# Expert-weight prefetch reordered on the SP DMA queue, and warm-up matmuls added on TensorE ahead of the tile loop

A Trainium2 kernel in raw Bass, reviewed for correctness before it was run.

## The reference

~~~python
import numpy as np
import jax
import jax.numpy as jnp
def _softmax(x, axis=-1):
    return jax.nn.softmax(x, axis=axis)
def _gelu(x):
    return jax.nn.gelu(x, approximate=True)
def _silu(x):
    return jax.nn.silu(x)
def _sigmoid(x):
    return jax.nn.sigmoid(x)
def _layernorm(x, axis=-1, eps=1e-05):
    m = jnp.mean(x, axis=axis, keepdims=True)
    v = jnp.var(x, axis=axis, keepdims=True)
    return (x - m) / jnp.sqrt(v + eps)
def _scatter_add(tgt, idx, src, axis=0):
    return tgt.at[idx].add(src)
def _segment_sum(src, seg, n):
    return jax.ops.segment_sum(src, seg, n)
kernel_name = 'mk_adaln_ffn_d1_seqx_r4_f331c0'
def setup_inputs(seed: int=0):
    np.random.seed(seed)
    _w = jnp.asarray
    def _rec_inputs():
        import jax
        import jax.numpy as jnp
        _rk = jax.random.key(seed)
        x = -7.109e-05 + 0.9999 * jax.random.normal(jax.random.fold_in(_rk, 1), (16, 256, 256), jnp.float32)
        _lenS = 256 - jax.random.randint(jax.random.fold_in(_rk, 7), (16,), 0, max(1, 256 // 4) + 1, jnp.int32)
        _lenS2 = 256 - jax.random.randint(jax.random.fold_in(_rk, 8), (16,), 0, max(1, 256 // 4) + 1, jnp.int32)
        cond_1024 = 0.00386106 + 1.00199 * jax.random.normal(jax.random.fold_in(_rk, 11), (16, 256), jnp.float32)
        return (x, cond_1024)
    x, cond_1024 = _rec_inputs()
    def _L0_cond_setup():
        import jax, jax.numpy as jnp
        import numpy as np
        import math
        IN_F = 256
        OUT_F = 256
        B = 16
        L = 1024
        key = jax.random.key(seed)
        k1, k2, k3 = jax.random.split(key, 3)
        Efou = jax.random.normal(k1, (B, L, IN_F), dtype=jnp.float32)
        y = jax.random.normal(k2, (B, IN_F), dtype=jnp.float32)
        weight = jax.random.normal(k3, (1, OUT_F, IN_F, 1), dtype=jnp.float32)
        return {'Efou': Efou, 'y': y, 'weight': weight}
    _L0_cond_all = _L0_cond_setup()
    _L0_cond_in = {k: v for k, v in _L0_cond_all.items() if k in ('weight',)}
    del _L0_cond_all
    def _L0_ffn_setup():
        import jax, jax.numpy as jnp
        import numpy as np
        NUM_EXPERTS = 8
        TOP_K = 2
        key = jax.random.key(seed)
        ks = jax.random.split(key, 6)
        B, S, D, F = (2, 512, 256, 1024)
        E = NUM_EXPERTS
        sd = 1.0 / np.sqrt(D)
        sf = 1.0 / np.sqrt(F)
        return {'x': jax.random.normal(ks[0], (B, S, D), dtype=jnp.float32), 'gate_w': jax.random.normal(ks[1], (E, D), dtype=jnp.float32) * sd, 'w1': jax.random.uniform(ks[2], (F, E, D), dtype=jnp.float32, minval=-sd, maxval=sd), 'b1': jax.random.uniform(ks[3], (E, F), dtype=jnp.float32, minval=-sd, maxval=sd), 'w2': jax.random.uniform(ks[4], (D, E, F), dtype=jnp.float32, minval=-sf, maxval=sf), 'b2': jax.random.uniform(ks[5], (E, D), dtype=jnp.float32, minval=-sf, maxval=sf)}
    _L0_ffn_all = _L0_ffn_setup()
    _L0_ffn_in = {k: v for k, v in _L0_ffn_all.items() if k in ('gate_w', 'w1', 'b1', 'w2', 'b2')}
    del _L0_ffn_all
    return {'x': x, 'cond_1024': cond_1024, 'L0_cond_weight': _L0_cond_in['weight'], 'L0_ffn_gate_w': _L0_ffn_in['gate_w'], 'L0_ffn_w1': _L0_ffn_in['w1'], 'L0_ffn_b1': _L0_ffn_in['b1'], 'L0_ffn_w2': _L0_ffn_in['w2'], 'L0_ffn_b2': _L0_ffn_in['b2']}
def reference(x, cond_1024, L0_cond_weight, L0_ffn_gate_w, L0_ffn_w1, L0_ffn_b1, L0_ffn_w2, L0_ffn_b2):
    import jax
    import jax.numpy as jnp
    def _L0_cond_ref(Efou, y, weight):
        import jax, jax.numpy as jnp
        import numpy as np
        import math
        IN_F = 256
        OUT_F = 256
        B = 16
        L = 1024
        b, img_size, in_f = Efou.shape
        out_f = weight.shape[1]
        scale = 1.0 / math.sqrt(in_f)
        w = scale * weight[:, :, :, 0] * y[:, None, :]
        dnorm = jax.lax.rsqrt(jnp.sum(w * w, axis=2, keepdims=True) + 1e-08)
        w = w * dnorm
        E = Efou.reshape(b, in_f, img_size)
        x = jnp.einsum('boi,bil->bol', w, E)
        return x.reshape(b, img_size, out_f)
    def _L0_ffn_ref(x, gate_w, w1, b1, w2, b2):
        import jax, jax.numpy as jnp
        import numpy as np
        NUM_EXPERTS = 8
        TOP_K = 2
        logits = jnp.einsum('bsd,ed->bse', x, gate_w)
        probs = jax.nn.softmax(logits, axis=-1)
        topk_probs, topk_idx = jax.lax.top_k(probs, TOP_K)
        oh = jax.nn.one_hot(topk_idx, NUM_EXPERTS, dtype=x.dtype)
        h = jnp.einsum('bsd,fed,bske->bskf', x, w1, oh)
        h = h + jnp.take(b1, topk_idx, axis=0)
        h = jax.nn.gelu(h)
        y = jnp.einsum('bskf,def,bske->bskd', h, w2, oh)
        y = y + jnp.take(b2, topk_idx, axis=0)
        out = jnp.sum(y * topk_probs[..., None], axis=-2)
        return out
    x = x + _L0_ffn_ref(_L0_cond_ref(x, cond_1024, L0_cond_weight), L0_ffn_gate_w, L0_ffn_w1, L0_ffn_b1, L0_ffn_w2, L0_ffn_b2)
    return x
_drawn_inputs = setup_inputs
def setup_inputs(seed=0):
    import zlib
    import numpy as np
    out = dict(_drawn_inputs(seed))
    spreads = {}
    factors = {'L0_ffn_b1': 8.0, 'L0_ffn_b2': 6.725}
    for name, (base, spread) in spreads.items():
        noise = np.random.default_rng([zlib.crc32(name.encode()), seed]).standard_normal(out[name].shape)
        drawn = base * np.exp(spread * noise) if base else spread * noise
        out[name] = jnp.asarray(drawn.astype(out[name].dtype))
    for name, factor in factors.items():
        out[name] = (out[name] * factor).astype(out[name].dtype)
    return out
~~~

## The kernel before

This version passed the check below.

Parts that the change does not touch are left out, as marked.

~~~python
from contextlib import ExitStack
import concourse.bass as bass
from concourse import mybir
P = 128
ALU = mybir.AluOpType
ACT = mybir.ActivationFunctionType
AX = mybir.AxisListType
F32 = mybir.dt.float32
F16 = mybir.dt.float16
BF16 = mybir.dt.bfloat16
I32 = mybir.dt.int32
F16_MAX = 65504.0
VERY_LOW = -3.0e38
def moe_kernel(nc, x, x_t, y_t, cond_w_t, gate_w_t, w1, b1, w2, b2, out):
    B, S, D = x.shape
    E = gate_w_t.shape[2]
    F = w1.shape[3]
    IC = S // P
    DC = D // P
    FC = F // P
    T = B * S
    Q = T // P
    TOP = 2
    SUB = 2
    N = SUB * P
    TILES = (TOP * T + E * (N - 1)) // N
    SURE = TOP * T // N
    U = TILES * SUB
    UX = U + 2 * SUB
    ROW = D + E
    W1C = DC * F
    WC = W1C + FC * D
    PIECES = 4
    POOL_PIECES = 3
    GROUP = 4
    NG = B // GROUP
    PAIRS = B // 2
    POOL_PAIRS = 6
    BF = 512 // N
    BANKS = FC // BF
    GW = 32
    COND_SCALE = 1.0 / float(S) ** 0.5
    with ExitStack() as ctx:
        def sb(name, shape, dt):
            return ctx.enter_context(nc.sbuf_tensor(name, shape, dt))
        def sem(name):
            return ctx.enter_context(nc.semaphore(name))
        w_hi = sb("w_hi", [P, E * WC], F16)
        w_lo = sb("w_lo", [P, E * WC], BF16)
        xt_sb = w_hi[:, E // 2 * WC:].bitcast(F32).rearrange("p (c b i) -> p c b i", c=DC, b=B)
        x_sb = w_lo[:, E // 2 * WC:].bitcast(F32).rearrange("p (c b l) -> p c b l", c=IC, b=B)
        HOTS = E // 2 * WC
        J = TOP * Q
        def hots(start, n):
            return w_hi[:, HOTS + J * start:HOTS + J * (start + n)].rearrange("p (j n) -> p j n", n=n)
        tokens_hot, lo_hot = hots(0, U), hots(U, P)
        stage = sb("stage", [P, PIECES, WC // PIECES], F32)
        x_rows = sb("x_rows", [P, 2, SUB, ROW], F32)
        x_hi = sb("x_hi", [P, DC, N], F16)
        x_lo = sb("x_lo", [P, DC, N], BF16)
        gates = sb("gates", [P, 2, SUB, 1], F32)
        act_h = sb("act_h", [P, BANKS, BF * N], F32)
        h_area = sb("h_area", [P, 2 * IC * 2 * ROW], F32)
        h_hi = h_area[:, 0:F * SUB // 2].bitcast(F16).rearrange("p (f n) -> p f n", n=N)
        h_lo = h_area[:, F * SUB // 2:F * SUB].bitcast(BF16).rearrange("p (f n) -> p f n", n=N)
        y_sum = sb("y_sum", [P, SUB, D], F32)
        y_out = sb("y_out", [P, 2, SUB, D], F32)
        gather_at = sb("gather_at", [P, 2, SUB], I32)
        scatter_at = sb("scatter_at", [P, 2, SUB], I32)
        b1_sb = sb("b1_sb", [P, E * FC], F32)
        b2_sb = sb("b2_sb", [P, E * D], F32)
        xs = act_h[:, :, :].rearrange("p (k c) n -> p k c n", k=2)
        rows_out = h_area[:, :].rearrange("p (k c j n) -> p k c j n", k=2, c=IC, j=2)
        cw = sb("cw", [P, IC, S], F32)
        cw_sq = y_out[:, 0, :, :]
        gw = sb("gw", [P, DC, GW], F32)
        gt_sb = sb("gt_sb", [P, 2, 512], F32)
        y_sb = sb("y_sb", [P, IC, B], F32)
        y_sq = sb("y_sq", [P, IC, B], F32)
        yg = sb("yg", [P, IC, B, E], F32)
        norm = sb("norm", [P, IC, B], F32)
        root = sb("root", [P, IC, B], F32)
        newton = sb("newton", [P, IC, B], F32)
        dn = sb("dn", [P, IC, B], F32)
        logits = sb("logits", [P, Q, E], F32)
        probs = sb("probs", [P, Q, E], F32)
        tmp = sb("tmp", [P, Q, E], F32)
        first = sb("first", [P, Q, E], F32)
        second = sb("second", [P, Q, E], F32)
        both = sb("both", [P, E, Q], BF16)
        top = sb("top", [P, Q], F32)
        pick = sb("pick", [P, Q], F32)
        total = sb("total", [P, Q], F32)
        g_all = sb("g_all", [P, Q, E], F32)
        upto = sb("upto", [P, E, Q], F32)
        slot_e = sb("slot_e", [P, E, Q], F32)
        count_i = sb("count_i", [P, E], I32)
        n_tiles = sb("n_tiles", [P, E], F32)
        end_tile = sb("end_tile", [P, E], F32)
        base = sb("base", [P, E], F32)
        slots = sb("slots", [P, TOP, Q], F32)
        slots_i = sb("slots_i", [P, TOP * Q], I32)
        part_i = sb("part_i", [P, 2, TOP * Q], I32)
        part_h = sb("part_h", [P, 2, TOP * Q], F16)
        empty = sb("empty", [P, U], F32)
        above = sb("above", [P, U], F32)
        gelu_first = sb("gelu_first", [P, 1], F32)
        rows_of = sb("rows_of", [P, UX], I32)
        pad_row = sb("pad_row", [P, U], F32)
        ended = x_rows[0:1, 0, :, :].rearrange("p s n -> p (s n)")[:, 0:(TILES + 1) * (E - 1)].rearrange(
            "p (t e) -> p t e", e=E - 1)
        expert_of_f = sb("expert_of_f", [1, TILES + 1], F32)
        expert_of = sb("expert_of", [1, TILES + 1], I32)
        used = sb("used", [1, 1], I32)
        ident = sb("ident", [P, P], F32)
        before = sb("before", [P, P], BF16)
        ones_bf = sb("ones_bf", [P, P], BF16)
        ones = sb("ones", [P, E], F32)
        zero_row = y_sum[:, :, :].rearrange("p s n -> p (s n)")[:, 0:ROW]
        rev = sb("rev", [P, E], F32)
        col = sb("col", [P, P], F32)
        col16 = sb("col16", [P, P], F16)
        payload = sb("payload", [P, Q], F16)
        not_first = sb("not_first", [P, E, Q], F32)
        rows_dram = nc.dram_tensor("rows_dram", [T + N, ROW], F32, kind="Internal").ap()
        bank = [ctx.enter_context(nc.psum_tensor(f"bank{i}", [P, 512], F32)) for i in range(8)]
        ps_gt = [bank[h] for h in range(2)]
        ps_g = [bank[2 + h][:, :].rearrange("p (b c j e) -> p b c j e", b=2, c=IC, j=4) for h in range(2)]
        ps_norm = bank[3][:, 0:IC * B].rearrange("p (c b) -> p c b", c=IC)
        ps_log = bank[0][:, 0:IC * B * E].rearrange("p (c n) -> p c n", c=IC)
        ps_before = bank[1][:, 0:E * Q]
        ps_count = bank[1][:, E * Q:2 * E * Q]
        ps_rows = bank[2][:, 0:U]
        ps_cond = [[bank[4 + 2 * k + c] for c in range(IC)] for k in range(2)]
        ps_h = [bank[j] for j in range(BANKS)]
        ps_xt = bank[4][:, 0:DC * N]
        ps_y = [bank[6 + m][:, 0:D] for m in range(SUB)]
        small_in = sem("small_in")
        xt_in = [sem(f"xt_in{i}") for i in range(NG)]
        x_in = [sem(f"x_in{i}") for i in range(NG)]
        b1_in = sem("b1_in")
        b2_in = sem("b2_in")
        w_in = [sem(f"w_in{i}") for i in range(PIECES)]
        gw_set = sem("gw_set")
        head_done = [sem(f"head_done{i}") for i in range(PIECES)]
        rest_done = [sem(f"rest_done{i}") for i in range(PIECES)]
        consts_ready = sem("consts_ready")
        pool_step = sem("pool_step")
        dve_step = sem("dve_step")
        sq_ready = sem("sq_ready")
        norm_done = sem("norm_done")
        norm_ready = sem("norm_ready")
        root_ready = sem("root_ready")
        gt_done = sem("gt_done")
        gt_taken = sem("gt_taken")
        g_done = sem("g_done")
        yg_ready = sem("yg_ready")
        logits_done = sem("logits_done")
        shifted_ready = sem("shifted_ready")
        exp_ready = sem("exp_ready")
        gates_ready = sem("gates_ready")
        pool_xs = sem("pool_xs")
        act_xs = sem("act_xs")
        cond_done = sem("cond_done")
        cond_out = sem("cond_out")
        gates_out = sem("gates_out")
        rows_stored = [sem(f"rows_stored{k}") for k in range(2)]
        pad_stored = sem("pad_stored")
        out_set = sem("out_set")
        both_ready = sem("both_ready")
        prefix_done = sem("prefix_done")
        gather_hots = sem("gather_hots")
        token_hots = sem("token_hots")
        place_hots = sem("place_hots")
        slots_done = sem("slots_done")
        tables_ready = sem("tables_ready")
        pool_passed = sem("pool_passed")
        picked = sem("picked")
        gathered = [sem(f"gathered{s}") for s in range(2)]
        turned = sem("turned")
        x_head = sem("x_head")
        x_ready = sem("x_ready")
        hidden = sem("hidden")
        gelu_done = sem("gelu_done")
        h_head = sem("h_head")
        h_ready = sem("h_ready")
        down_done = sem("down_done")
        y_taken = sem("y_taken")
        y_ready = sem("y_ready")
        added = sem("added")
        FIRST = E - 1
        ROUNDS = (SURE - 1 - FIRST) // 2
        LAST = FIRST + 2 * ROUNDS
        LAST_ROUNDS = (TILES - LAST) // 2
        assert LAST + 2 * LAST_ROUNDS == TILES and LAST < SURE
        block = ctx.enter_context(nc.Block())
        def piece(t, e, i):
            width = WC // PIECES
            return t[:, e * WC + i * width:e * WC + (i + 1) * width]
        def rest_of(engine, ops, e, i):
            engine.wait_ge(head_done[i], e + 1)
            ops.tensor_tensor(piece(w_lo, e, i), stage[:, i, :], piece(w_hi, e, i),
                              ALU.subtract).then_inc(rest_done[i], 1)
        @block.sync
        def _(sp):
            sp.wait_ge(gw_set, 1)
            sp.dma_start(gw[:, :, 0:E], gate_w_t.rearrange("c p e -> p c e")).then_inc(small_in, 16)
            sp.dma_start(y_sb[:, :, :], y_t.rearrange("c p b -> p c b")).then_inc(small_in, 16)
            sp.dma_start(cw[:, :, :], cond_w_t.rearrange("c p o -> p c o")).then_inc(small_in, 16)
            def samples(g):
                return slice(g * GROUP, (g + 1) * GROUP)
            def load_x(g):
                for c in range(IC):
                    sp.dma_start(x_sb[:, c, samples(g), :], x[samples(g), c * P:(c + 1) * P, :].rearrange(
                        "b p l -> p b l")).then_inc(x_in[g], 16)
            def load_w(e, k):
                src = (w1, w2)[k][e].rearrange("p a b -> p (a b)")
                n = PIECES // 2
                width = WC // PIECES
                for i in range(n):
                    if e > 0:
                        sp.wait_ge(rest_done[k * n + i], e)
                    sp.dma_start(stage[:, k * n + i, :],
                                 src[:, i * width:(i + 1) * width]).then_inc(w_in[k * n + i], 16)
            for g in range(NG):
                for c in range(DC):
                    sp.dma_start(xt_sb[:, c, samples(g), :], x_t[samples(g), c * P:(c + 1) * P, :].rearrange(
                        "b p i -> p b i")).then_inc(xt_in[g], 16)
            for g in range(NG // 2):
                load_x(g)
            load_w(0, 0)
            for g in range(NG // 2, NG):
                load_x(g)
            rows = rows_dram[0:T, :].rearrange("(b c p) l -> c p b l", b=B, c=IC)
            out_rows = out[0:T, :].rearrange("(b c p) l -> c p b l", b=B, c=IC)
            def init_out(n):
                for c in range(IC):
                    pair = slice(2 * n, 2 * n + 2)
                    sp.dma_start(out_rows[c][:, pair, :], x_sb[:, c, pair, :]).then_inc(out_set, 16)
            for n in range(PAIRS):
                sp.wait_ge(cond_out, n + 1)
                sp.wait_ge(gates_out, n + 1)
                for c in range(IC):
                    sp.dma_start(rows[c][:, 2 * n:2 * n + 2, :],
                                 rows_out[:, n % 2, c, :, :]).then_inc(rows_stored[n % 2], 16)
                if n == 0:
                    init_out(0)
                if n == 1:
                    load_w(0, 1)
                if n == 2:
                    sp.wait_ge(consts_ready, 1)
                    for m in range(SUB):
                        pad = slice(T + m * P, T + (m + 1) * P)
                        sp.dma_start(rows_dram[pad, :], zero_row).then_inc(pad_stored, 16)
                        sp.dma_start(out[pad, :], zero_row[:, 0:D]).then_inc(pad_stored, 16)
                    sp.dma_start(b1_sb[:, :], b1).then_inc(b1_in, 16)
                if n == 3:
                    load_w(1, 0)
                if n == 4 or n == 5:
                    init_out(n - 3)
            sp.wait_ge(gathered[0], 16 * SUB)
            load_w(1, 1)
            sp.dma_start(b2_sb[:, :], b2.partition_broadcast(P)).then_inc(b2_in, 16)
            for n in range(3, PAIRS):
                init_out(n)
            for e in range(2, E):
                load_w(e, 0)
                load_w(e, 1)
        @block.gpsimd
        def _(pool):
            steps = [0]
            def step(ins):
                steps[0] += 1
                ins.then_inc(pool_step, 1)
                pool.wait_ge(pool_step, steps[0])
            pool.memset(gw[:, :, :], 0.0).then_inc(gw_set, 1)
            pool.memset(ident[:, :], 0.0)
            pool.memset(ones_bf[:, :], 1.0)
            pool.memset(ones[:, :], 1.0)
            pool.memset(not_first[:, :, :], 1.0)
            step(pool.memset(zero_row, 0.0))
            pool.iota(col[:, :], [[1, P]], base=0, channel_multiplier=0,
                      allow_small_or_imprecise_dtypes=True)
            pool.iota(col16[:, :], [[1, P]], base=0, channel_multiplier=0,
                      allow_small_or_imprecise_dtypes=True)
            for h in range(2):
                samples = slice(h * B // 2, (h + 1) * B // 2)
                pool.iota(payload[:, :].rearrange("p (c b) -> p c b", c=IC)[:, :, samples],
                          [[P, IC], [S, B // 2]], base=-T // 2 if h == 0 else 1,
                          channel_multiplier=1, allow_small_or_imprecise_dtypes=True)
            pool.iota(pad_row[:, :], [[0, TILES], [P, SUB]], base=T // 2, channel_multiplier=1,
                      allow_small_or_imprecise_dtypes=True)
            pool.iota(rows_of[:, U:UX], [[0, 2], [P, SUB]], base=T, channel_multiplier=1)
            pool.iota(rev[:, :], [[-1, E]], base=E, channel_multiplier=0,
                      allow_small_or_imprecise_dtypes=True)
            pool.memset(not_first[:, :, 0:1], 0.0)
            pool.affine_select(out=ident[:, :], in_=ident[:, :], compare_op=ALU.not_equal, fill=1.0,
                               base=0, pattern=[[-1, P]], channel_multiplier=1)
            step(pool.affine_select(out=before[:, :], in_=ones_bf[:, :], compare_op=ALU.is_gt,
                                    fill=0.0, base=0, pattern=[[1, P]], channel_multiplier=-1))
            pool.memset(gates[:, :, :, :], 0.0).then_inc(consts_ready, 1)
            pool.wait_ge(small_in, 48)
            def scale_pair(n):
                if n % 2 == 0:
                    pool.wait_ge(x_in[n // 2], 16 * IC)
                if n >= 2:
                    pool.wait_ge(cond_done, n - 1)
                for k in range(2):
                    b = 2 * n + k
                    last = pool.tensor_scalar(xs[:, n % 2, 1, k * D:(k + 1) * D],
                                              x_sb[:, 1, b, :], y_sb[:, 1, b:b + 1], 1.0,
                                              ALU.mult, ALU.mult)
                last.then_inc(pool_xs, 1)
            for n in range(4):
                scale_pair(n)
            rest_of(pool, pool, 0, 0)
            rest_of(pool, pool, 0, 1)
            scale_pair(4)
            scale_pair(5)
            for k in range(TOP):
                pool.wait_ge(gather_hots, k + 1)
                hot = tokens_hot[:, k * Q:(k + 1) * Q, :]
                pool.tensor_tensor(hot, hot, payload[:, :].unsqueeze(2).to_broadcast([P, Q, U]),
                                   ALU.mult).then_inc(token_hots, 1)
            rest_of(pool, pool, 0, 2)
            def pick_rows(to, t, s):
                pool.tensor_copy(to[:, s, :], rows_of[:, bass.ds(t * SUB, SUB)]).then_inc(picked, 1)
            def numbers(ap):
                return bass.IndirectOffsetOnAxis(ap=ap.bitcast(mybir.dt.uint32), axis=0)
            def gather(s):
                for m in range(SUB):
                    pool.indirect_dma_start(
                        out=x_rows[:, s, m, :], out_offset=None, in_=rows_dram,
                        in_offset=numbers(gather_at[:, s, m:m + 1])).then_inc(gathered[s], 16)
            def carry_wait():
                pool.sem_inc(pool_passed, 1)
            pool.wait_ge(tables_ready, 1)
            for s in range(2):
                pick_rows(gather_at, s, s)
            pool.wait_ge(rows_stored[0], 16 * IC * (PAIRS // 2))
            pool.wait_ge(rows_stored[1], 16 * IC * (PAIRS // 2))
            pool.wait_ge(pad_stored, 64)
            pool.wait_ge(picked, 2)
            for s in range(2):
                gather(s)
            def tile_step(t, s, r, expert=None):
                pick_rows(scatter_at, t, s)
                pool.wait_ge(gathered[s], 16 * SUB * (r + 1))
                pool.wait_ge(x_ready, t + 1)
                pick_rows(gather_at, t + 2, s)
                pool.wait_ge(picked, 2 * t + 4)
                carry_wait()
                gather(s)
                if expert is not None:
                    for i in range(POOL_PIECES):
                        rest_of(pool, pool, expert, i)
                pool.wait_ge(y_ready, t + 1)
                if isinstance(t, int) and t == 0:
                    pool.wait_ge(out_set, 16 * IC * PAIRS)
                if not (isinstance(t, int) and t == 0):
                    pool.wait_ge(added, 16 * SUB * t)
                carry_wait()
                for m in range(SUB):
                    pool.indirect_dma_start(
                        out=out, out_offset=numbers(scatter_at[:, s, m:m + 1]),
                        in_=y_out[:, s, m, :], in_offset=None, compute_op=ALU.add,
                    ).then_inc(added, 16)
            for t in range(FIRST):
                tile_step(t, t % 2, t // 2, t + 1)
            with pool.Fori(0, ROUNDS) as r:
                for i in range(2):
                    tile_step(r * 2 + (FIRST + i), (FIRST + i) % 2, r + (FIRST + i) // 2)
            tiles = pool.value_load(used[0:1, 0:1], min_val=SURE, max_val=TILES)
            with pool.Fori(0, LAST_ROUNDS) as r:
                for i in range(2):
                    t = r * 2 + (LAST + i)
                    with pool.If(t < tiles):
                        tile_step(t, (LAST + i) % 2, r + (LAST + i) // 2)
                        pool.wait_ge(added, 16 * SUB * (t + 1))
        @block.scalar
        def _(act):
            act.wait_ge(norm_ready, 1)
            nc.scalar.activation(root[:, :, :], norm[:, :, :], ACT.Sqrt).then_inc(root_ready, 1)
            for h in range(2):
                act.wait_ge(gt_done, h + 1)
                nc.scalar.copy(gt_sb[:, h, :], ps_gt[h][:, :]).then_inc(gt_taken, 1)
            act.wait_ge(small_in, 48)
            def scale_pair(n):
                if n % 2 == 0:
                    act.wait_ge(x_in[n // 2], 16 * IC)
                if n >= 2:
# ... lines 392 to 404 left out
            g_v = g_all[:, :, :].rearrange("p (c b) e -> p c b e", c=IC)
            for n in range(PAIRS):
                k = n % 2
                pair = slice(2 * n, 2 * n + 2)
                if n + 2 < PAIRS:
                    scale_pair(n + 2)
                act.wait_ge(cond_done, n + 1)
# ... lines 412 to 444 left out
        def _(dve):
# ... lines 446 to 544 left out
            for k in range(TOP):
                q = slice(k * Q, (k + 1) * Q)
                v.tensor_tensor(lo_hot[:, q, :], col16[:, :].unsqueeze(1).to_broadcast([P, Q, P]),
                                part_h[:, 1, q].unsqueeze(2).to_broadcast([P, Q, P]),
                                ALU.is_equal).then_inc(place_hots, 1)
# ... lines 550 to 576 left out
                v.tensor_copy(gates[:, s, :, :], x_rows[:, s, :, bass.ds(D + e, 1)])
                weights_complete(0, t, e)
                dve.wait_ge(x_head, t + 1)
                v.tensor_tensor(x_lo[:, :, :].rearrange("p c n -> p (c n)"), ps_xt,
                                x_hi[:, :, :].rearrange("p c n -> p (c n)"),
                                ALU.subtract).then_inc(x_ready, 1)
            def split_h(t, j):
                if j == 0:
                    e = None
                    if isinstance(t, int):
                        e = dve.value_load(expert_of[0:1, bass.ds(t, 1)], min_val=0, max_val=E - 1)
                    weights_complete(1, t, e)
                dve.wait_ge(gelu_done, FC * t + BF * (j + 1))
                if j == 0 and not (isinstance(t, int) and t < 1):
                    dve.wait_ge(down_done, t)
                f = slice(j * BF, (j + 1) * BF)
                a = act_h[:, j, :].rearrange("p (f n) -> p f n", n=N)
                v.tensor_scalar(h_hi[:, f, :], a, F16_MAX, -F16_MAX,
                                ALU.min, ALU.max).then_inc(h_head, 1)
                dve.wait_ge(h_head, BANKS * t + j + 1)
                v.tensor_tensor(h_lo[:, f, :], a, h_hi[:, f, :], ALU.subtract).then_inc(h_ready, 1)
            def finish_y(t, s):
                e = dve.value_load(expert_of[0:1, bass.ds(t, 1)], min_val=0, max_val=E - 1)
                dve.wait_ge(down_done, t + 1)
                if isinstance(t, int) and t == 0:
                    dve.wait_ge(b2_in, 16)
                for m in range(SUB):
                    v.tensor_tensor(y_sum[:, m, :], ps_y[m], b2_sb[:, bass.ds(e * D, D)],
                                    ALU.add).then_inc(y_taken, 1)
                if not (isinstance(t, int) and t < 2):
                    dve.wait_ge(added, 16 * SUB * (t - 1))
                dve.wait_ge(y_taken, SUB * (t + 1))
                for m in range(SUB):
                    last = v.tensor_scalar(y_out[:, s, m, :], y_sum[:, m, :], gates[:, s, m, 0:1],
                                           None, ALU.mult)
                last.then_inc(y_ready, 1)
            def tile_step(t, s, expert=None):
                if expert is not None:
                    head_of(expert, 0)
                for j in range(BANKS):
                    split_h(t, j)
                    if j == 0 and expert is not None:
                        head_of(expert, 1)
                split_x(t + 1, 1 - s)
                if expert is not None:
                    head_of(expert, 2)
                    head_of(expert, 3)
                    rest_of(dve, v, expert, 3)
                finish_y(t, s)
            dve.wait_ge(tables_ready, 1)
            split_x(0, 0)
            for t in range(FIRST):
                tile_step(t, t % 2, t + 1)
            with dve.Fori(0, ROUNDS) as r:
                for i in range(2):
                    tile_step(r * 2 + (FIRST + i), (FIRST + i) % 2)
            tiles = dve.value_load(used[0:1, 0:1], min_val=SURE, max_val=TILES)
            with dve.Fori(0, LAST_ROUNDS) as r:
                for i in range(2):
                    t = r * 2 + (LAST + i)
                    with dve.If(t < tiles):
                        tile_step(t, (LAST + i) % 2)
        @block.tensor
        def _(pe):
            mm = nc.tensor.matmul
            pe.wait_ge(sq_ready, 1)
            for o in range(IC):
                for c in range(IC):
                    last = mm(ps_norm[:, o, :], cw_sq[:, c, o * P:(o + 1) * P], y_sq[:, c, :],
                              start=(c == 0), stop=(c == IC - 1))
            last.then_inc(norm_done, 1)
            for h in range(2):
                for j in range(4):
                    n = 4 * h + j
                    if n % 2 == 0:
                        pe.wait_ge(xt_in[n // 2], 16 * DC)
                    for c in range(DC):
                        last = mm(ps_gt[h][GW * j:GW * (j + 1), :], gw[:, c, :],
                                  xt_sb[:, c, 2 * n:2 * n + 2, :].rearrange("p b i -> p (b i)"),
                                  start=(c == 0), stop=(c == DC - 1))
                last.then_inc(gt_done, 1)
                if h == 0:
                    pe.wait_ge(consts_ready, 1)
                else:
                    pe.wait_ge(norm_ready, 1)
                pe.wait_ge(gt_taken, h + 1)
                for k in range(4):
                    last = nc.tensor.transpose(bank[2 + h][:, k * P:(k + 1) * P],
                                               gt_sb[:, h, k * P:(k + 1) * P], ident[:, :])
                last.then_inc(g_done, 1)
            pe.wait_ge(yg_ready, 2)
            for o in range(IC):
                for c in range(IC):
                    last = mm(ps_log[:, o, :], cw[:, c, o * P:(o + 1) * P],
                              yg[:, c, :, :].rearrange("p b e -> p (b e)"),
                              start=(c == 0), stop=(c == IC - 1))
            last.then_inc(logits_done, 1)
            def cond_pair(n):
                pe.wait_ge(act_xs, n + 1)
                if n < POOL_PAIRS:
                    pe.wait_ge(pool_xs, n + 1)
                if n >= 2:
                    pe.wait_ge(cond_out, n - 1)
                for o in range(IC):
                    for c in range(IC):
                        last = mm(ps_cond[n % 2][o][:, :], cw[:, c, o * P:(o + 1) * P],
                                  xs[:, n % 2, c, :], start=(c == 0), stop=(c == IC - 1))
                last.then_inc(cond_done, 1)
            cond_pair(0)
            cond_pair(1)
            pe.wait_ge(both_ready, 1)
            pe.wait_ge(consts_ready, 1)
            both_f = both[:, :, :].rearrange("p e q -> p (e q)")
            mm(ps_before, before[:, :], both_f, start=True, stop=True)
            mm(ps_count, ones_bf[:, :], both_f, start=True, stop=True).then_inc(prefix_done, 1)
            for n in range(2, PAIRS):
                cond_pair(n)
            for j in range(J):
                if j % Q == 0:
                    pe.wait_ge(token_hots, j // Q + 1)
                    pe.wait_ge(place_hots, j // Q + 1)
                last = mm(ps_rows, lo_hot[:, j, :], tokens_hot[:, j, :], start=(j == 0),
                          stop=(j == J - 1))
            last.then_inc(slots_done, 1)
            pe.wait_ge(tables_ready, 1)
            def turn(t, s, r):
                pe.wait_ge(gathered[s], 16 * SUB * (r + 1))
                if not (isinstance(t, int) and t < 1):
                    pe.wait_ge(x_ready, t)
                for c in range(DC):
                    for m in range(SUB):
                        last = nc.tensor.transpose(ps_xt[:, c * N + m * P:c * N + (m + 1) * P],
                                                   x_rows[:, s, m, c * P:(c + 1) * P], ident[:, :])
                last.then_inc(turned, 1)
            def up(t):
                e = pe.value_load(expert_of[0:1, bass.ds(t, 1)], min_val=0, max_val=E - 1)
                pe.wait_ge(x_ready, t + 1)
                for f in range(FC):
                    j = f // BF
                    if f % BF == 0 and not (isinstance(t, int) and t < 1):
                        pe.wait_ge(gelu_done, FC * (t - 1) + BF * (j + 1))
                    to = ps_h[j][:, f % BF * N:(f % BF + 1) * N]
                    for c in range(DC):
                        at = bass.ds(e * WC + (c * F + f * P), P)
                        mm(to, w_hi[:, at], x_hi[:, c, :], start=(c == 0), stop=False)
                        mm(to, w_hi[:, at], x_lo[:, c, :], start=False, stop=False)
                        last = mm(to, w_lo[:, at], x_hi[:, c, :], start=False, stop=(c == DC - 1))
                    if f % BF == BF - 1:
                        last.then_inc(hidden, 1)
                return e
            def down(t, e):
                if not (isinstance(t, int) and t < 1):
                    pe.wait_ge(y_taken, SUB * t)
                for f in range(FC):
                    if f % BF == 0:
                        pe.wait_ge(h_ready, BANKS * t + f // BF + 1)
                    at = bass.ds(e * WC + (W1C + f * D), D)
                    for m in range(SUB):
                        rows = slice(m * P, (m + 1) * P)
                        mm(ps_y[m], h_hi[:, f, rows], w_hi[:, at], start=(f == 0), stop=False)
                        mm(ps_y[m], h_hi[:, f, rows], w_lo[:, at], start=False, stop=False)
                        last = mm(ps_y[m], h_lo[:, f, rows], w_hi[:, at], start=False,
                                  stop=(f == FC - 1))
                last.then_inc(down_done, 1)
            def tile_step(t, s, r):
                e = up(t)
                turn(t + 1, 1 - s, r)
                down(t, e)
            turn(0, 0, 0)
            tile_step(0, 0, 0)
            with pe.Fori(0, (LAST - 1) // 2) as r:
                tile_step(r * 2 + 1, 1, r + 1)
                tile_step(r * 2 + 2, 0, r + 1)
            tiles = pe.value_load(used[0:1, 0:1], min_val=SURE, max_val=TILES)
            with pe.Fori((LAST - 1) // 2, (TILES - 1) // 2) as r:
                for i in range(2):
                    t = r * 2 + (1 + i)
                    with pe.If(t < tiles):
                        tile_step(t, 1 - i, r + 1)
def kernel(x, cond_1024, L0_cond_weight, L0_ffn_gate_w, L0_ffn_w1, L0_ffn_b1, L0_ffn_w2, L0_ffn_b2):
    import numpy as np
    import concourse.bacc as bacc
    from concourse.bass_utils import run_bass_kernel_spmd
    x = np.asarray(x)
    B, S, D = x.shape
    E, F = L0_ffn_b1.shape
    w1, w2 = np.asarray(L0_ffn_w1), np.asarray(L0_ffn_w2)
    arrays = {
        "x": x,
        "x_t": x.transpose(0, 2, 1),
        "y_t": np.asarray(cond_1024).T.reshape(S // P, P, B),
        "cond_w_t": np.asarray(L0_cond_weight)[0, :, :, 0].T.reshape(S // P, P, S),
        "gate_w_t": np.asarray(L0_ffn_gate_w).T.reshape(D // P, P, E),
        "w1": w1.transpose(1, 2, 0).reshape(E, D // P, P, F).transpose(0, 2, 1, 3),
        "b1": np.asarray(L0_ffn_b1).reshape(E, F // P, P).transpose(2, 0, 1).reshape(P, -1),
        "w2": w2.transpose(1, 2, 0).reshape(E, F // P, P, D).transpose(0, 2, 1, 3),
        "b2": np.asarray(L0_ffn_b2).reshape(-1),
    }
    nc = bacc.Bacc("TRN2", target_bir_lowering=False, num_devices=1)
    ins, aps = {}, []
    for name, a in arrays.items():
        a = np.ascontiguousarray(a)
        ins[f"in_{name}"] = a
        aps.append(nc.dram_tensor(f"in_{name}", a.shape, mybir.dt.from_np(a.dtype),
                                  kind="ExternalInput").ap())
    out = nc.dram_tensor("out", (B * S + 2 * P, D), F32, kind="ExternalOutput").ap()
    moe_kernel(nc, *aps, out)
    got = run_bass_kernel_spmd(nc, [ins], core_ids=[0]).results[0]["out"]
    return got[:B * S].reshape(B, S, D)
~~~

## The change

The SP queue now issues expert 2's w1 load between two halves of the output initialisation, and its w2 load after them, so the weight stream starts earlier. `init_out(2)` leaves the store loop for the batch after the first gather. On TensorE, `WARM` = 24 dummy matmuls of `ones_bf` against part of the finished one-hot table run into bank 5 while the first gather is in flight. They keep the array's clock up, so the first expert tile starts at full rate, and nobody reads their result.

~~~diff
--- before.py
+++ after.py
@@ -38,8 +38,9 @@
     POOL_PAIRS = 6
     BF = 512 // N
     BANKS = FC // BF
     GW = 32
+    WARM = 24
     COND_SCALE = 1.0 / float(S) ** 0.5
     with ExitStack() as ctx:
         def sb(name, shape, dt):
             return ctx.enter_context(nc.sbuf_tensor(name, shape, dt))
@@ -255,16 +256,20 @@
                         sp.dma_start(out[pad, :], zero_row[:, 0:D]).then_inc(pad_stored, 16)
                     sp.dma_start(b1_sb[:, :], b1).then_inc(b1_in, 16)
                 if n == 3:
                     load_w(1, 0)
-                if n == 4 or n == 5:
-                    init_out(n - 3)
+                if n == 4:
+                    init_out(1)
             sp.wait_ge(gathered[0], 16 * SUB)
             load_w(1, 1)
             sp.dma_start(b2_sb[:, :], b2.partition_broadcast(P)).then_inc(b2_in, 16)
-            for n in range(3, PAIRS):
+            for n in range(2, PAIRS // 2 + 1):
                 init_out(n)
-            for e in range(2, E):
+            load_w(2, 0)
+            for n in range(PAIRS // 2 + 1, PAIRS):
+                init_out(n)
+            load_w(2, 1)
+            for e in range(3, E):
                 load_w(e, 0)
                 load_w(e, 1)
         @block.gpsimd
         def _(pool):
@@ -698,8 +703,11 @@
                 last = mm(ps_rows, lo_hot[:, j, :], tokens_hot[:, j, :], start=(j == 0),
                           stop=(j == J - 1))
             last.then_inc(slots_done, 1)
             pe.wait_ge(tables_ready, 1)
+            idle = lo_hot[:, 0:4, :].rearrange("p j n -> p (j n)")
+            for i in range(WARM):
+                mm(bank[5][:, :], ones_bf[:, :], idle, start=(i == 0), stop=(i == WARM - 1))
             def turn(t, s, r):
                 pe.wait_ge(gathered[s], 16 * SUB * (r + 1))
                 if not (isinstance(t, int) and t < 1):
                     pe.wait_ge(x_ready, t)
~~~

## The check

The check is the build for the chip, then a run in the instruction-level simulator with its race detector on. The run must end, and the outputs must be finite and agree with the reference within bounds. The ways it can end:

A. it passes
B. a data race: two accesses to the same memory (SBUF, PSUM or DRAM) that nothing orders, a PSUM bank conflict among them
C. a semaphore race: a wait that different increments can meet, or an increment or clear that is not ordered with a wait and can change what the wait sees
D. deadlock or hang: instructions wait on each other for ever, whether the build finds the cycle, the simulator stops, or the run times out
E. NaN or inf turns up in an output or on the way
F. wrong values: finite, but they differ from the reference by more than the check allows
G. a read of memory that was never written or still holds another tile's data, or an access out of bounds
H. the build refuses the kernel: no space, an operand or instruction that the hardware rules do not allow, or a check of the builder such as low-precision accumulation
I. the chip stops the program with an error

## The review, before the run

Sizes: T = 4096, Q = 32, U = 78, J = 64, TILES = 39, SURE = 32, WC = 4096, PAIRS = 8, IC = 2.

**SP queue, counts.** `init_out` runs for 0, 1, then 2–4, then 5–7. That is 8 × IC × 16 = 256 increments, which equals `pool.wait_ge(out_set, 16 * IC * PAIRS)`. No pair is lost or repeated.

**SP queue, deadlock.** `load_w(2, 0)` now stands before `init_out(5..7)` and waits for `rest_done[0]` and `rest_done[1]` to reach 2. Pool makes those increments in `tile_step(0, ..., 1)`, through `rest_of(pool, pool, expert, i)`, before its `out_set` wait. DVE's heads for expert 1 need only `load_w(1, 0)` and `load_w(1, 1)`, both issued earlier. There is no cycle. `load_w(2, 1)` needs `rest_done[2]` and `rest_done[3]` at 2, and neither depends on `out_set`.

**x_sb against w_lo.** `x_sb` lies over experts 4–7 of `w_lo`. Pool's first write there is in tile 3, after its own `out_set` wait in tile 0. DVE's `rest_of(dve, v, 4, 3)` follows `finish_y(2)`, which waited for `added` ≥ 32. That increment comes from a scatter issued after `out_set`. Later initialisation is therefore still safe.

**stage and w_in.** Each reload waits on `rest_done`, so a piece never has two loads in flight on one `w_in`. Safe.

**Warm-up operands.** `ones_bf` is covered by the earlier `consts_ready` wait. `idle` is `lo_hot[:, 0:4, :]`, 512 contiguous F16 columns covered by `place_hots`. Mixed F16/BF16 operands already occur in `up`. 512 fp32 columns fill exactly one bank, and the start/stop flags form one group. The region belongs to expert 5 in `w_hi`. DVE overwrites it only in tile 4, after x splits that depend on PE's later `turned` increments. Safe and finite.

**Warm-up destination: the place that deserves the least trust.** `bank[5]` is not a spare bank. `ps_cond = [[bank[4 + 2 * k + c] ...` makes it `ps_cond[0][1]`, last written by `cond_pair(6)`. ACT drains pair n after `act.wait_ge(cond_done, n + 1)`. The freeing signal for pair 6 is `cond_out` ≥ 7.

PE never waits for that value. Its last such wait is in `cond_pair(7)`, `pe.wait_ge(cond_out, n - 1)`, which is 6 and covers pairs 0–5. `act_xs` ≥ 8 does not help, because ACT runs `scale_pair(7)` at loop trip 5, before it drains pair 6.

After that PE waits for `token_hots` (Pool), `place_hots` (DVE) and `tables_ready`. The tables derive from `slots_done`, routing data and DVE/Pool work. Nothing visible in that chain passes through ACT's drain of pair 6. ACT at trip 6 may also be held by the reuse of `rows_out[:, 0]`, which depends on a DMA store, so it can run late.

Before the change the first write to a drained conditioning bank was `turn(0, 0, 0)` into bank 4. It sits behind `pe.wait_ge(gathered[s], ...)`. Pool gathers only after all `rows_stored`, and SP stores the last pair only after `cond_out` ≥ 8, so that wait closed the hazard. The warm-up block stands before it. TensorE's write and ACT's read of the same bytes in bank 5 are then unordered, and the Trainium skill's PSUM page says two engines on one bank and quadrant at once is a collision error.

The escape is left-out DVE code that waits for `cond_out` ≥ 7, or another late ACT signal, before `tables_ready`. The visible names give no reason for one. The values would probably survive, since the one-hot work usually outlasts the drain, but a race detector needs an ordering edge.

**Numerics.** Later banks and outputs never read bank 5, so no wrong value arises from the dummy sums themselves.

Chances: A 23%, B 69%, C 2%, D 2%, E 0.5%, F 1.5%, G 0.5%, H 1%, I 0.5%.

Forecast: B

## The result

The version failed with a data race.

~~~text
PsumBankConflict: PSUM bank conflict (core 0): PE WRITE(bank5) and the earlier Activation READ(bank5) both use PSUM bank 5, partitions 0-31, and nothing orders them: the earlier instruction is Activation instruction #59 and engine PE is only synchronized with Activation instructions through #54. Two engines may not access one 2048-byte PSUM bank within the same 32-partition quadrant at the same time, reads included and whether or not their bytes overlap (here partitions 0-127 on Activation and 0-127 on PE): the bank is one single-ported RAM per partition and the hardware does not arbitrate. On trn2 the NEFF runs to completion and NRT reports TRAINIUM_NC_ERROR_TYPE_PSUM_COLLISION (NRT_EXEC_COMPLETED_WITH_ERR, code 1004), a colliding read can return corrupted data and a colliding Activation or DVE write is mostly dropped; measured for every pairing of a PE write, an Activation read or write and a DVE read or write in one block, clean across quadrants and across banks. Order the two with a semaphore wait, or put them on different banks. (neuron-cc's scheduler fences such pairs, in a pass concourse does not run; Tile serializes the accesses to each PSUM bank.)
Prior Instruction I-762 : ACT Activation out=[dt.float32@h_area_set+792:[[2112, 128], [1, 256]]] in=[dt.float32@bank5_set+256:[[512, 128], [1, 256]], 0, dt.float32@dn_set+29:[[32, 128], [1, 1]], 0] func=ActivationFunctionType.Copy  update:S[cond_out]++1
Current Instruction I-2419 :  PE Matmult wait:S[tables_ready]>=1 out=[dt.float32@bank5_set:[[512, 128], [1, 512]]] in=[dt.float16@w_hi_set+21376:[[32768, 128], [1, 512]], dt.bfloat16@ones_bf_set:[[128, 128], [1, 128]]] start_tensor_calc=True stop_tensor_calc=False tile_size=(128, 128) tile_position=(0, 0) 
~~~

## The repair

A later version passed the same check. Against the failing version:

~~~diff
--- before.py
+++ after.py
@@ -700,19 +700,19 @@
                 if j % Q == 0:
                     pe.wait_ge(token_hots, j // Q + 1)
                     pe.wait_ge(place_hots, j // Q + 1)
                 last = mm(ps_rows, lo_hot[:, j, :], tokens_hot[:, j, :], start=(j == 0),
                           stop=(j == J - 1))
             last.then_inc(slots_done, 1)
             pe.wait_ge(tables_ready, 1)
             idle = lo_hot[:, 0:4, :].rearrange("p j n -> p (j n)")
             for i in range(WARM):
-                mm(bank[5][:, :], ones_bf[:, :], idle, start=(i == 0), stop=(i == WARM - 1))
+                mm(bank[0][:, :], ones_bf[:, :], idle, start=(i == 0), stop=(i == WARM - 1))
             def turn(t, s, r):
                 pe.wait_ge(gathered[s], 16 * SUB * (r + 1))
                 if not (isinstance(t, int) and t < 1):
                     pe.wait_ge(x_ready, t)
                 for c in range(DC):
                     for m in range(SUB):
                         last = nc.tensor.transpose(ps_xt[:, c * N + m * P:c * N + (m + 1) * P],
                                                    x_rows[:, s, m, c * P:(c + 1) * P], ident[:, :])
                 last.then_inc(turned, 1)
~~~

## Why

**The fault.** The added warm-up matmul writes a bank whose last reader PE has not yet waited for:

`mm(bank[5][:, :], ones_bf[:, :], idle, start=(i == 0), stop=(i == WARM - 1))`

Bank 5 is not spare at that point. `ps_cond = [[bank[4 + 2 * k + c] for c in range(IC)] for k in range(2)]` makes it `ps_cond[0][1]`, the second output half of every even conditioning pair.

**Which read it is.** The message identifies the ACT instruction.
- Its scale is `dn_set+29`. `dn` is `[P, IC, B]` with IC = 2 and B = 16, so 29 = 16 + 13: c = 1, sample 13, the second sample of pair 6.
- Its output is `h_area_set+792`. In `rows_out`, with ROW = 264, k = 0, c = 1, j = 1 gives 528 + 264 = 792, the buffer half of an even pair.
- Its input starts at column 256 of bank 5, where the second sample of the pair lies.

It also carries the increment of `cond_out`. SP's `sp.wait_ge(cond_out, n + 1)` expects one increment per pair, so this is the seventh.

**Which write it is.** The PE instruction has `start_tensor_calc=True stop_tensor_calc=False`, so it is the warm-up matmul with i = 0. Its moving operand `w_hi_set+21376` is 16384 + 64 × 78, the start of `lo_hot`.

**Why nothing orders them.** The last wait on `cond_out` that PE makes is in `cond_pair(7)`: `pe.wait_ge(cond_out, n - 1)` asks for 6, which covers pairs 0 to 5. ACT issues `scale_pair(7)` at trip n = 5, before the drain of pair 6, so `act_xs` at 8 says nothing about that drain.

After that PE waits for `token_hots`, `place_hots` and `tables_ready`. By the tool's account these bring PE's knowledge of ACT only to #54, while the read is #59.

The version before the change had no such access. After `cond_pair(6)` no later PE code uses bank 5: `ps_h` is banks 0 to 3, `ps_xt` bank 4, `ps_y` banks 6 and 7. Bank 4 is reused in `turn(0, 0, 0)`, but behind `pe.wait_ge(gathered[s], 16 * SUB * (r + 1))`. Pool gathers only after all `rows_stored`, and SP stores the last pair only after `cond_out` reaches 8. The warm-up stands ahead of that wait.

**The repair.** One line changes: the destination becomes `bank[0]`. That bank held `ps_gt[0]` and `ps_log`. ACT's copy of the first is covered by `pe.wait_ge(gt_taken, h + 1)`. The reader of `ps_log` is in lines left out. Routing must use the logits before `both_ready`, which PE has already waited for, and the passing run agrees.

The next writer of bank 0 is `up(0)`, on PE itself, with `start=(c == 0)` overwriting all 512 columns. This cures the fault: the conflicting access is gone, and the drain of pair 6 is no longer followed by any write to bank 5.

The rest of the change, meaning the reordered `load_w` and `init_out` calls on SP, stays untouched in the passing version and has no part in the failure.

Keeping bank 5 behind `pe.wait_ge(cond_out, PAIRS - 1)` would also order the two, at the cost of a possible wait (not run).

**Not settled.** The drain loop of ACT is partly left out, so which instruction #54 is cannot be counted. Nor is it shown how close in time the two accesses came.

## On a chip

The fault is real on a chip if any warm-up matmul runs before ACT has finished draining pair 6. The PSUM page of the Trainium skill says a TensorE write and a ScalarE read on one bank and quadrant at once raise `PSUM_COLLISION` with status 1004, and the colliding read mostly returns wrong data; a drain after the write would read the dummy sums. Whether the one-hot work in between always outlasts the drain is shown by nothing here.

## The review in hindsight

The forecast was right. The deciding step was to map `bank[5]` back to `ps_cond[0][1]` and compare the count that frees pair 6, `cond_out` ≥ 7, with the largest value PE waits for, which is 6. The tool's `dn_set+29` confirms pair 6. Noticing that `gathered` had been the old ordering, and that the new block stands before it, explains why the earlier version could reuse bank 4.

One flaw is real. The numerics paragraph says "Later banks and outputs never read bank 5, so no wrong value arises from the dummy sums themselves." The drain of pair 6 reads bank 5 and feeds `rows_out`. If it came after the write, the dummy sums would reach the token rows. The paragraph took as given the order that the one before it had found missing.

The remark that "The values would probably survive" is an estimate of timing that no line supports.

## What to carry to other kernels

A PSUM bank that no later code writes is not thereby free: find its last reader and check that the new writer's waits cover that reader, directly or through other engines, with the numbers written out. When work is inserted ahead of an existing wait, list what that wait was ordering, because the inserted code gets none of it from that wait. Matmuls whose result is discarded still claim their bank. For such writes, prefer a bank whose earlier readers the writing engine has already waited for, and which that engine overwrites next.
